# A change to a kernel

A Trainium2 kernel in raw Bass. Each change is traced through the code before it is run; then its result is given, and at the end why.

## The kernel

This version passes the check below. Parts that the changes do not touch are left out, as marked.

~~~python
from contextlib import ExitStack
import concourse.bass as bass
from concourse import mybir
P = 128
B = 16
T = 38
D = 256
NT = 5
NP = NT * P
NTOK = B * T
TPT = P // B
NH, HD = 16, 16
KD = D // P
KP = 768 // P
HID = 1024
KH = HID // P
NE, F = 16, 512
# ... lines 18 to 26 stand in the diff
PA, PW, PB, PK, PV, PR = range(6)
NV = 6
HG = 8
CW = D // HG
ST = 2 * HD * HD
ROW = HG * NV * CW
F32 = mybir.dt.float32
I32 = mybir.dt.int32
ALU = mybir.AluOpType
# ... lines 36 to 42 stand in the diff
        self.eng, self.sem, self.n = eng, sem, 0
    def __call__(self, ins):
        self.n += 1
        ins.then_inc(self.sem, 1)
        self.eng.wait_ge(self.sem, self.n)
def pipeline(eng, stages, count, unroll, peel):
    last = max(lag for _, lag in stages)
    assert peel % unroll == 0 and count % unroll == 0 and peel >= last
    for k in range(peel):
        for fn, lag in stages:
            if k >= lag:
                fn(k - lag, (k - lag) % unroll)
    with eng.Fori(peel // unroll, count // unroll) as i:
        for u in range(unroll):
            for fn, lag in stages:
                fn(i * unroll + (u - lag), (u - lag) % unroll)
    for k in range(count, count + last):
# ... lines 60 to 65 stand in the diff
            return ctx.enter_context(nc.sbuf_tensor(name, shape, dt))
        def sem(name):
            return ctx.enter_context(nc.semaphore(name))
        def dram(name, shape):
            return nc.dram_tensor(name, shape, F32, kind="Internal").ap()
        psum = ctx.enter_context(nc.psum_tensor("psum", [P, 8 * 512], F32))
        def ps(bank, lo, hi, rows=P):
            return psum[0:rows, bank * 512 + lo:bank * 512 + hi]
# ... lines 74 to 76 left out
        xs_dram = dram("xs_dram", [TRASH + P, D])
        ys_dram = dram("ys_dram", [TRASH + P, D])
        ident, tri, ones = sb("ident", [P, P]), sb("tri", [P, P]), sb("ones", [P, P])
        neghalf = sb("neghalf", [P, NH])
        cst = sb("cst", [P, NCST])
# ... lines 82 to 92 left out
        wsd = sb("wsd", [P, KF, D])
        wrt = sb("wrt", [P, KD, NE])
# ... lines 95 to 99 left out
        h_tok = sb("h_tok", [P, NT, D])
        xn_tok = sb("xn_tok", [P, NT, D])
        xnT = sb("xnT", [P, KD, B + NP])
# ... lines 103 to 107 left out
        r2 = sb("r2", [P, 10240])
# ... lines 109 to 120 left out
        wgu = carve(r1, 0, RING, KD, 2 * F)
        wdn = carve(r1, RING * KD * 2 * F, RING, KF, D)
# ... lines 123 to 145 left out
        shT = carve(r2, 0, KF, NP)
        gshT = carve(r2, 2560, NP)
        xs_tok = carve(r2, 3200, NT, D)
        xsS = carve(r2, 4480, RING, D)
        xsT = carve(r2, 5504, RING, KD, C)
        sgE = carve(r2, 6272, 2, KF * C)
        actE = carve(r2, 7040, 2, KF * C)
        ysS = carve(r2, 7808, 2, D)
        ysum = carve(r2, 8320, NT, D)
        ygat = g_tok
        ss, rn = sb("ss", [P, NH]), sb("rn", [P, NH])
        sa = sb("sa", [P, CW])
        bs = sb("bs", [P, NT, NH])
        gmu, gva, grs = sb("gmu", [P, NT, NH]), sb("gva", [P, NT, NH]), sb("grs", [P, NT, NH])
        fst = sb("fst", [P, NT, 6])
        nb, cthr, rinv = sb("nb", [P, 2, 5]), sb("cthr", [P, 2, 5]), sb("rinv", [P, 2, 5])
        lg, oh, rt1 = sb("lg", [P, NT, NE]), sb("oh", [P, NT, NE]), sb("rt1", [P, NT, NE])
        rt5 = sb("rt5", [P, 8, NT])
# ... lines 164 to 171 stand in the diff
                                                     ("emb", "tern", "rw", "cst", "mid", "late")]
        dve_step, act_step, pool_step, pe_step = [sem(f"{n}_step") for n in ("dve", "act", "pool", "pe")]
        consts_set = sem("consts_set")
        abs_sum, abs_row, abs_one, abs_all = [sem("abs_" + n) for n in ("sum", "row", "one", "all")]
        tern_ready, rows2_mm, rows2_set, bc2_mm, bc2_set = [sem(n) for n in (
            "tern_ready", "rows2_mm", "rows2_set", "bc2_mm", "bc2_set")]
        emb_mm = sem("emb_mm")
        h_ready, ve_ready, rstd_ready, xn_ready, xT_mm, xT_ready = [sem(n) for n in (
# ... lines 180 to 197 left out
            "q_mm", "q_ready", "v_mm", "v_ready", "v_out")]
        v_loaded = [sem("v_loaded0"), sem("v_loaded1")]
        qm_zero, qm_ready, sc_mm, sc_ready, nb_ready, keep_ready, exp_ready, pm_ready, rinv_ready, pn_ready = [
            sem(n) for n in ("qm_zero", "qm_ready", "sc_mm", "sc_ready", "nb_ready", "keep_ready", "exp_ready",
                             "pm_ready", "rinv_ready", "pn_ready")]
        top_step, sum_ready = sem("top_step"), sem("sum_ready")
        pt_mm, pt_ready, pv_mm, pv_ready, ot_mm, ot_ready, ao_mm = [sem(n) for n in (
            "pt_mm", "pt_ready", "pv_mm", "pv_ready", "ot_mm", "ot_ready", "ao_mm")]
# ... lines 206 to 212 stand in the diff
        x_loaded = [sem(f"x_loaded{i}") for i in range(RING)]
# ... lines 214 to 221 stand in the diff
        CHUNKS = [(j, (min(TPT, T - TPT * j)) // 2) for j in range(NT)]
        def tcol(t, v):
            return scan_in[:, bass.ds(t * (NV * CW) + v * CW, CW)].rearrange("p (h j) -> p h j", h=2)
        def along_i(v):
            return v.unsqueeze(2).broadcast_to([P, 2, HD, HD])
        def along_j(v):
            return v.unsqueeze(3).broadcast_to([P, 2, HD, HD])
        def s4(v):
            return v.rearrange("p (h i j) -> p h i j", h=2, i=HD)
        def wgu_src(e):
            return a["gate_up"][e].rearrange("(k p) n -> p k n", p=P)
        def wdn_src(e):
            return a["down"][e].rearrange("(k p) n -> p k n", p=P)
        block = ctx.enter_context(nc.Block())
        @block.sync
        def _(sp):
            def load_patches(j):
                lo, hi = max(2 * B, j * P), min(NTOK, (j + 1) * P)
# ... lines 240 to 263 left out
            sp.dma_start(cst[:], a["cst"]).then_inc(l_mid, 16)
            sp.dma_start(wat[:], a["wat"].rearrange("p (w k n) -> p w k n", w=4, k=KD)).then_inc(l_mid, 16)
            sp.dma_start(tri[:], a["tri"]).then_inc(l_late, 16)
            sp.dma_start(wsh[:], a["wsh"].rearrange("p (k n) -> p k n", k=KD)).then_inc(l_late, 16)
            sp.dma_start(wsd[:], a["wsd"].rearrange("p (k n) -> p k n", k=KF)).then_inc(l_late, 16)
            sp.dma_start(wrt[:], a["wrt"].rearrange("p (k n) -> p k n", k=KD)).then_inc(l_late, 16)
            sp.dma_start(thr[:], a["thr"].broadcast_to([P, 1])).then_inc(l_late, 16)
            def repack(j):
# ... lines 272 to 278 left out
                dst = scan_in[:, j * TPT * NV * CW:(j * TPT + steps) * NV * CW]
                sp.dma_start(dst.rearrange("p (t x) -> p t x", t=steps),
                             packed_dram[j * P:j * P + steps * B].rearrange("(t b) (h x) -> (b h) t x", b=B, h=HG))\
                  .then_inc(scan_loaded, 16)
            def fetch_o(j):
                steps = CHUNKS[j][1] * 2
                sp.wait_ge(o_copied, j * TPT // 2 + steps // 2 + 1)
                src = o_scan[:, j * TPT * CW:(j * TPT + steps) * CW].rearrange("p (t c) -> p t c", t=steps)
                sp.dma_start(o_dram[j * P:j * P + steps * B].rearrange("(t b) (h c) -> (b h) t c", b=B, h=HG), src)\
                  .then_inc(o_out, 16)
                sp.wait_ge(o_out, 16 * (j + 1))
# ... lines 290 to 300 stand in the diff
            fetch_o(0)
            repack(4)
            for j in range(1, NT):
                fetch_o(j)
            sp.wait_ge(bonus_ready, NT)
            sp.wait_ge(scan_pool, SCAN_POOL * T + 1)
            sp.wait_ge(scan_dve, SCAN_DVE * T + 2)
            def load_w(e, s):
                sp.dma_start(wgu[:, s], wgu_src(e)).then_inc(w_loaded[s], 16)
                sp.dma_start(wdn[:, s], wdn_src(e)).then_inc(w_loaded[s], 16)
            for e in range(RING):
                load_w(e, e)
            for j in range(NT):
                sp.wait_ge(v_ready, j + 1)
                sp.dma_start(v_dram[j * P:(j + 1) * P], g_tok[:, j]).then_inc(v_out, 16)
            sp.wait_ge(v_out, 16 * NT)
            v_img = v_dram[0:NTOK].rearrange("(t b) c -> b t c", b=B)
            def load_v(n, s):
                if not isinstance(n, int) or n >= 2:
# ... lines 320 to 349 stand in the diff
                sp.dma_start(out[j * P:j * P + n], xn_tok[0:n, j]).then_inc(stored, 16)
            sp.wait_ge(stored, 16 * NT)
        @block.tensor
        def _(pe):
            mm = nc.tensor.matmul
            def layer(dst, lhs, rhs, chunks, inc=None):
                for k in range(chunks):
                    ins = mm(dst, lhs(k), rhs(k), start=(k == 0), stop=(k == chunks - 1))
                return ins
# ... lines 359 to 367 left out
            def abs_row_of(i, bank, k0, kn):
                pe.wait_ge(abs_sum, i + 1)
                for k in range(kn):
                    ins = mm(ps(bank, k * P, (k + 1) * P, 1), absum[:, k0 + k:k0 + k + 1], ident[:],
                             start=True, stop=True)
                ins.then_inc(abs_row, 1)
            def abs_to_all(i, bank):
                pe.wait_ge(abs_one, i + 1)
                mm(ps(bank, 0, 1), ones[0:1, :], tern[0:1, 3 * i:3 * i + 1], start=True, stop=True)\
                    .then_inc(abs_all, 1)
            pe.wait_ge(l_emb, 16 * 6)
            for j in range(NT):
# ... lines 380 to 382 left out
                dst = ps(j % 2, 0, D)
                for k in range(KP):
                    mm(dst, xT[:, k, j * P:(j + 1) * P], tokw[:, k], start=(k == 0), stop=False)
                mm(dst, selT[0:40, j * P:(j + 1) * P], table[0:40], start=False, stop=True).then_inc(emb_mm, 1)
# ... lines 387 to 390 left out
            def project(j):
# ... lines 392 to 399 left out
                layer(ps(2 + j % 2, 0, D), lambda k: m[:, 0, k], lambda k: w4[:, 0, k], KD)
                layer(ps(2 + j % 2, D, 2 * D), lambda k: m[:, 2, k], lambda k: w4[:, 1, k], KD)
                layer(ps(4 + j % 2, 0, D), lambda k: m[:, 3, k], lambda k: w4[:, 2, k], KD)
                layer(ps(4 + j % 2, D, D + P, 64), lambda k: lora_a[:, k, 0:64], lambda k: m[:, 1, k], KD)
                layer(ps(4 + j % 2, D + P, D + 2 * P, 64), lambda k: lora_a[:, k, 64:128], lambda k: m[:, 4, k], KD)\
                    .then_inc(proj_mm, 1)
            def lora_out(j):
# ... lines 407 to 409 left out
                ins = mm(ps(6 + j % 2, 0, D), lwT[0:65, j % 2], wlb[:], start=True, stop=True)
                if j == 0:
                    ins.then_inc(o_mm, 1)
                mm(ps(6 + j % 2, D, 2 * D), laT[0:65, j % 2], alb[:], start=True, stop=True).then_inc(z_mm, 1)
            def scan_out(j):
                def pair(q, ready, slot):
# ... lines 416 to 418 left out
                    for jj in range(HD):
                        ins = mm(ps(0, 0, 2 * CW), ident[:], src[:, jj], start=(jj == 0), stop=(jj == HD - 1))
                    ins.then_inc(o_mm, 1)
                lo, n = j * TPT // 2, CHUNKS[j][1]
                with pe.Fori(0, (n - 1) // 2) as i:
# ... lines 424 to 439 left out
            def gate_hidden():
                pe.wait_ge(rT_ready, NT)
                pe.wait_ge(lora_ready, NT)
                for lo, hi in ((0, 512), (512, NP)):
                    ins = layer(psum[:, 4 * 512 + lo:4 * 512 + hi], lambda k: lora_a[:, k, P:2 * P],
                                lambda k: rT[:, k, lo:hi], KD)
                ins.then_inc(ga_mm, 1)
            def gate():
                pe.wait_ge(sg_ready, 1)
                pe.wait_ge(l_mid, 48)
                for j in range(NT):
                    if j >= 2:
                        pe.wait_ge(g_ready, j - 1)
                    mm(ps(6 + j % 2, 0, D), sgT[:, j * P:(j + 1) * P], glb[:], start=True, stop=False)
                    mm(ps(6 + j % 2, 0, D), ones[0:1, :], brow[0:1, 0], start=False, stop=True).then_inc(g_mm, 1)
# ... lines 455 to 475 left out
            for j in range(NT):
# ... lines 477 to 486 left out
                layer(ps(3 + j % 2, 0, D), lambda k: xnT[:, k, B + j * P:B + (j + 1) * P],
# ... lines 488 to 493 left out
            for m in range(KH):
# ... lines 495 to 499 left out
                if m == 5:
                    pe.wait_ge(tern_ready, 2)
                    for c, col in ((0, LN2G), (1, LN2B)):
                        ins = layer(ps(6 + c, 0, D, 1), lambda k: pvec[:, col + k:col + k + 1],
                                    lambda k: w2t[:, k], KH)
                    ins.then_inc(rows2_mm, 1)
                if m == 6:
                    pe.wait_ge(rows2_set, 1)
                    for c in range(2):
                        ins = mm(ps(6, c * D, (c + 1) * D), ones[0:1, :], row2[0:1, c], start=True, stop=True)
# ... lines 510 to 513 left out
                for lo, hi in ((0, 512), (512, NP)):
                    ins = layer(psum[:, base + lo:base + hi], lambda k: w1t[:, k, m * P:(m + 1) * P],
                                lambda k: xnT[:, k, B + lo:B + hi], KD)
# ... lines 517 to 520 left out
            for j in range(NT):
                if j >= 2:
                    pe.wait_ge(h_ready, 2 * NT + j - 1)
                layer(ps(6 + j % 2, 0, D + 1), lambda k: hgT[:, k, j * P:(j + 1) * P], lambda k: w2g[:, k], KH)
                mm(ps(6 + j % 2, 300, 301), sqT[:, 0, j * P:(j + 1) * P], ones[:, 0:1], start=True, stop=True)\
# ... lines 526 to 530 left out
            for w in range(2):
                for m in range(KD):
# ... lines 533 to 535 left out
                    for lo, hi in ((0, 512), (512, NP)):
                        ins = layer(psum[:, base + lo:base + hi], lambda k: wat[:, w, k, m * P:(m + 1) * P],
                                    lambda k: xnT[:, k, B + lo:B + hi], KD)
                    ins.then_inc(q_mm, 1)
            for j in range(NT):
                if j >= 2:
                    pe.wait_ge(v_ready, j - 1)
                layer(ps(j % 2, 0, D), lambda k: xnT[:, k, B + j * P:B + (j + 1) * P],
# ... lines 544 to 546 left out
            def plain(dst):
                mm(dst, ones[0:1, 0:64], ones[0:1, 0:1], start=True, stop=True)
            def scores(n, s):
# ... lines 550 to 552 left out
                key = [kT[:, bass.ds(n * T + half * (B * T), T)] for half in range(2)]
                for tile, (at, half) in enumerate(((0, 0), (128, 0), (256, 0), (512, 1), (640, 1))):
                    dst = ps(s, tile * T, (tile + 1) * T)
                    both = tile == 2
                    ins = mm(dst, qm[:, s, at:at + P], key[half], start=True, stop=not both)
                    if both:
                        ins = mm(dst, qm[:, s, 384:512], key[1], start=False, stop=True)
# ... lines 560 to 568 left out
            def values(n, s):
# ... lines 570 to 574 left out
                for hh in range(NH):
                    ins = mm(ps(6 + s, hh * HD, (hh + 1) * HD, T), ptS[0:T, s, hh * T:(hh + 1) * T],
# ... lines 577 to 585 left out
            pipeline(pe, [(scores, 0), (turn_probs, 2), (values, 3), (turn_out, 4)], B, 2, 4)
            pe.wait_ge(ot_ready, B)
            for j in range(NT):
                if j >= 2:
                    pe.wait_ge(h_ready, 3 * NT + j - 1)
                dst = ps(2 + j % 2, 0, D)
                for k in range(KD):
                    mm(dst, xnT[:, k, B + j * P:B + (j + 1) * P], wat[:, 3, k], start=(k == 0), stop=False)
                mm(dst, ones[0:1, :], brow[0:1, 2], start=False, stop=True).then_inc(ao_mm, 1)
            pe.wait_ge(l_late, 16 * 5)
# ... lines 596 to 614 stand in the diff
                        ins = layer(psum[:, bnk * 512 + lo:bnk * 512 + hi],
                                    lambda k: wsh[:, k, u * F + f * P:u * F + (f + 1) * P],
# ... lines 617 to 628 stand in the diff
                                              ident[0:C, 0:C])
                return ins
            def item_gu(s, u):
                for f in range(2 * KF):
                    ins = layer(ps(2 + 2 * u + f // KF, (f % KF) * C, (f % KF + 1) * C),
                                lambda k: wgu[:, s, k, f * P:(f + 1) * P], lambda k: xsT[:, s, k], KD)
                return ins
            def item_y(s, u):
                return layer(ps(6 + u, 0, D, C), lambda k: actE[:, u, k * C:(k + 1) * C],
                             lambda k: wdn[:, s, k], KF)
            def expert_T(e, s):
                pe.wait_ge(x_loaded[s], (e - s) * (16 // RING) + 16 if not isinstance(e, int) else 16 * (e // RING) + 16)
                if not isinstance(e, int) or e >= 2:
                    pe.wait_ge(ex_ready, e - 1)
                item_T(s, s % 2).then_inc(ex_mm, 1)
            def expert_gu(e, s):
                pe.wait_ge(ex_ready, e + 1)
                pe.wait_ge(w_loaded[s], (e - s) * (32 // RING) + 32 if not isinstance(e, int) else 32 * (e // RING) + 32)
                if not isinstance(e, int) or e >= 2:
                    pe.wait_ge(act_ready, e - 1)
                item_gu(s, s % 2).then_inc(gu_mm, 1)
            def expert_y(e, s):
                pe.wait_ge(act_ready, e + 1)
# ... lines 652 to 668 stand in the diff
            step = Link(act, act_step)
            for j in range(NT):
                act.wait_ge(emb_mm, j + 1)
                fn(h_tok[:, j], ps(j % 2, 0, D), ACT.Copy).then_inc(h_ready, 1)
            def turned(s, j):
                act.wait_ge(xT_mm, NT * s + j + 1)
                src = ps(j % 2, 256, 512).rearrange("p (k n) -> p k n", k=KD)
                dst = xnT[:, :, B + j * P:B + (j + 1) * P]
                if s == 1:
                    fn(dst[:, 0], src[:, 0], ACT.Identity, scale=pvec[:, LN1G:LN1G + 1], bias=pvec[:, LN1B:LN1B + 1])
                    fn(dst[:, 1], src[:, 1], ACT.Identity, scale=pvec[:, LN1G + 1:LN1G + 2],
                       bias=pvec[:, LN1B + 1:LN1B + 2]).then_inc(xT_ready, 1)
                else:
                    fn(dst, src, ACT.Copy).then_inc(xT_ready, 1)
            for j in range(NT):
                turned(0, j)
            def lora(j):
# ... lines 686 to 689 left out
                ins = fn(laT[0:64, j % 2], ps(4 + j % 2, D + P, D + 2 * P, 64), ACT.Copy)
                if j == 0:
                    ins.then_inc(o_copied, 1)
                fn(lwT[0:64, j % 2], lwT[0:64, j % 2], ACT.Copy, scale=2.0, bias=-1.0).then_inc(lora_ready, 1)
                fn(g_tok[:, j], ps(2 + j % 2, 0, D), ACT.Copy)
                fn(pack[:, j, :, PR], ps(2 + j % 2, 0, D).rearrange("p (h c) -> p h c", h=HG), ACT.Copy)
                fn(pack[:, j, :, PV], ps(4 + j % 2, 0, D).rearrange("p (h c) -> p h c", h=HG), ACT.Copy)\
                    .then_inc(rv_packed, 1)
            def gates(j):
# ... lines 699 to 705 left out
                fn(pack[:, j, :, PW], w_tok.rearrange("p (h c) -> p h c", h=HG), ACT.Copy, scale=EXP_MINUS_HALF)\
# ... lines 707 to 712 left out
            def scan_copy(j, between=None):
                def pair(q):
                    act.wait_ge(o_mm, q + 2)
                    fn(o_scan[:, bass.ds(q * (2 * CW), 2 * CW)], ps(0, 0, 2 * CW), ACT.Copy).then_inc(o_copied, 1)
                end = j * TPT // 2 + CHUNKS[j][1]
                with act.Fori(j * TPT // 2, end - 1) as q:
# ... lines 719 to 721 left out
                pair(end - 1)
            def gate_turned():
                for j in range(NT):
                    act.wait_ge(rT_mm, j + 1)
                    fn(rT[:, :, j * P:(j + 1) * P], ps(6 + j % 2, 0, 256).rearrange("p (k n) -> p k n", k=KD),
                       ACT.Copy).then_inc(rT_ready, 1)
# ... lines 728 to 730 left out
            def gate():
                for j in range(NT):
                    act.wait_ge(g_mm, j + 1)
                    fn(g_tok[:, j], ps(6 + j % 2, 0, D), ACT.Copy).then_inc(g_ready, 1)
# ... lines 735 to 760 left out
            for j in range(NT):
                act.wait_ge(yT_mm, j + 1)
                fn(xnT[:, :, B + j * P:B + (j + 1) * P],
                   ps(1 + j % 2, 256, 512).rearrange("p (k n) -> p k n", k=KD), ACT.Copy).then_inc(yT_ready, 1)
# ... lines 765 to 772 left out
            fn(bc2[:].rearrange("p r n -> p (r n)"), ps(6, 0, 2 * D), ACT.Copy).then_inc(bc2_set, 1)
            for j in range(NT):
                turned(2, j)
            for w in range(2):
                for m in range(KD):
                    base = 2 * (1 + w * KD + m if w * KD + m < 3 else 1) * 512
                    dst = qT[:, m] if w == 0 else kT[:, m * B * T:(m + 1) * B * T]
                    act.wait_ge(q_mm, w * KD + m + 1)
                    fn(dst.rearrange("p (b t) -> p b t", b=B),
                       psum[:, base:base + NTOK].rearrange("p (t b) -> p b t", b=B), ACT.Copy).then_inc(q_ready, 1)
            for j in range(NT):
                act.wait_ge(v_mm, j + 1)
                fn(g_tok[:, j], ps(j % 2, 0, D), ACT.Copy).then_inc(v_ready, 1)
            def copy_scores(n, s):
# ... lines 787 to 790 left out
                fn(scS[:, s].rearrange("p i k -> p (i k)"), ps(s, 0, 5 * T), ACT.Copy).then_inc(sc_ready, 1)
# ... lines 792 to 799 left out
            def copy_probs(n, s):
# ... lines 801 to 803 left out
                fn(ptS[0:T, s, 0:NTOK], psum[0:T, (2 + 2 * s) * 512:(2 + 2 * s) * 512 + NTOK], ACT.Copy)\
                    .then_inc(pt_ready, 1)
            def copy_o(n, s):
# ... lines 807 to 809 left out
                fn(oS[0:T, s], ps(6 + s, 0, D, T), ACT.Copy).then_inc(pv_ready, 1)
            def copy_oT(n, s):
                act.wait_ge(ot_mm, n + 1)
                for k in range(KD):
                    flat = xnT[:].rearrange("p k n -> p (k n)")
                    dst = flat[:, bass.DynSlice(n + (B + k * (B + NP)), T, step=B)]
                    ins = fn(dst, ps(6 + s, 256 + k * T, 256 + (k + 1) * T), ACT.Copy)
                ins.then_inc(ot_ready, 1)
            pipeline(act, [(copy_scores, 0), (exps, 0), (copy_probs, 2), (copy_o, 3), (copy_oT, 4)], B, 2, 4)
# ... lines 819 to 825 stand in the diff
            act.wait_ge(h_ready, 4 * NT)
            for j in range(NT):
                ins = fn(xs_tok[:, j], xn_tok[:, j], ACT.Copy, scale=rt5[:, 1, j:j + 1])
            ins.then_inc(xs_ready, 1)
            for f in range(KF):
                act.wait_ge(sh_mm, 2 * f + 1)
                if f >= 1:
                    act.wait_ge(sh_ready, f)
                fn(gshT, psum[:, 4 * 512:4 * 512 + NP], ACT.Silu).then_inc(sh_silu, 1)
            def item_xT(s, bnk=0):
                return fn(xsT[:, s], ps(bnk, 0, KD * C).rearrange("p (k n) -> p k n", k=KD), ACT.Copy)
            def expert_xT(e, s):
                act.wait_ge(ex_mm, e + 1)
                if not isinstance(e, int) or e >= RING:
                    act.wait_ge(gu_mm, e - RING + 1)
                item_xT(s, s % 2).then_inc(ex_ready, 1)
            def expert_silu(e, s):
                act.wait_ge(gu_mm, e + 1)
                if not isinstance(e, int) or e >= 2:
                    act.wait_ge(act_ready, e - 1)
                fn(sgE[:, s % 2], ps(2 + 2 * (s % 2), 0, KF * C), ACT.Silu).then_inc(silu_ready, 1)
            def expert_copy(e, s):
                act.wait_ge(y_mm, e + 1)
                if isinstance(e, int):
                    if e >= 2:
                        act.wait_ge(ys_out[s % 2], 16 * (e // 2))
# ... lines 852 to 867 stand in the diff
            step = Link(dve, dve_step)
            v.memset(ones[:], 1.0).then_inc(consts_set, 1)
            v.memset(xnT[:, :, 0:B], 0.0)
            v.memset(neghalf[:], -0.5)
            v.memset(w2g[:, :, D:D + 1], 1.0)
            v.memset(xT[:, :, 0:2 * B], 0.0)
            v.memset(xT[:, :, NTOK:NP], 0.0)
            v.memset(lwT[64:65], 1.0)
            v.memset(laT[64:65], 1.0).then_inc(consts_set, 1)
            def ternary(i, wt, k0, kn, bank):
                w, below, c = wt[:].rearrange("p k n -> p (k n)"), sr[:].rearrange("p s u x -> p (s u x)"), 3 * i
                v.tensor_reduce(absum[:, k0:k0 + kn], wt[:], X, ALU.add, apply_absolute_value=True)\
                    .then_inc(abs_sum, 1)
                dve.wait_ge(abs_row, i + 1)
                v.tensor_reduce(tern[0:1, c:c + 1], psum[0:1, bank * 512:bank * 512 + kn * P], X, ALU.add)\
# ... lines 883 to 888 left out
                step(v.tensor_scalar(w, w, tern[:, c + 2:c + 3], 0.5, ALU.mult, ALU.is_gt))
                return v.tensor_tensor(w, w, below, ALU.subtract)
            def ln_stats(s, j):
                dve.wait_ge(h_ready, NT * s + j + 1)
                step(v.bn_stats(stat[:, j], h_tok[:, j]))
# ... lines 894 to 899 left out
            def ln_apply(s, j):
                dve.wait_ge(rstd_ready, NT * s + j + 1)
                v.tensor_scalar(xn_tok[:, j], h_tok[:, j], mv[:, j, 0:1], rstd[:, j:j + 1], ALU.subtract, ALU.mult)\
# ... lines 903 to 912 left out
            def mixes(j):
                dve.wait_ge(xT_ready, j + 1)
                now = xnT[:, :, B + j * P:B + (j + 1) * P]
                if j >= 1:
                    dve.wait_ge(mix_ready, j)
                step(v.tensor_tensor(delta, xnT[:, :, j * P:(j + 1) * P], now, ALU.subtract))
# ... lines 919 to 937 left out
            def keys_norm(j):
                dve.wait_ge(sq_ready, j + 1)
                step(v.tensor_reduce(ss[:], sqk.rearrange("p (h d) -> p h d", h=NH), X, ALU.add))
# ... lines 941 to 943 left out
                dst = pack[:, j, :, PA]
                step(v.tensor_tensor(dst.rearrange("p h (o c) -> p h o c", o=2), hoc(kk),
                                     rn[:].rearrange("p (h o) -> p h o", h=HG).unsqueeze(3).broadcast_to([P, HG, 2, HD]),
                                     ALU.mult))
                v.scalar_tensor_tensor(pack[:, j, :, PB], dst, -1.0, hc(a_tok[:, j % 2]), ALU.mult, ALU.mult)\
                    .then_inc(k_packed, 1)
            def scan(j):
# ... lines 951 to 955 left out
                def step_of(q, u, lead, pair):
# ... lines 957 to 966 left out
                    v.tensor_reduce(sa[:], prod.rearrange("p (x j) -> p x j", j=HD), X, ALU.add)\
# ... lines 968 to 981 left out
                with dve.Fori(0, (n - 1) // 2) as i:
# ... lines 983 to 1013 left out
            for j in range(NT):
                dve.wait_ge(rk_ready, j + 1)
                v.tensor_reduce(bs[:, j], bonus[:, j].rearrange("p (h d) -> p h d", h=NH), X, ALU.add)\
# ... lines 1017 to 1023 left out
            for j in range(NT):
                dve.wait_ge(o_loaded, 16 * (j + 1))
                o = heads(xn_tok[:, j])
                step(v.tensor_reduce(gmu[:, j], o, X, ALU.add))
                v.scalar_tensor_tensor(o, spread(gmu[:, j]), -1.0 / HD, o, ALU.mult, ALU.add).then_inc(cen_ready, 1)
            for j in range(NT):
                dve.wait_ge(gsq_ready, j + 1)
                step(v.tensor_reduce(gva[:, j], gsq[:, j].rearrange("p (h d) -> p h d", h=NH), X, ALU.add))
# ... lines 1032 to 1042 left out
            def add_to_h(src):
                def add(j):
                    src_ap, s, n = src(j)
                    dve.wait_ge(s, n)
                    v.tensor_tensor(h_tok[:, j], h_tok[:, j], src_ap, ALU.add).then_inc(h_ready, 1)
# ... lines 1048 to 1072 left out
            def ffn_apply(j):
# ... lines 1074 to 1076 left out
                v.tensor_tensor(h_tok[:, j], h_tok[:, j], xn_tok[:, j], ALU.add).then_inc(h_ready, 1)
# ... lines 1078 to 1088 left out
            step(v.tensor_scalar(thr5[:], cst[:, C_PADROW:C_PADROW + 5], thr[:], None, ALU.add))
            def plain():
                v.memset(cell[:, 0:1], 0.0)
            def first(n, k):
# ... lines 1093 to 1096 left out
            def sum_probs(n, s):
                dve.wait_ge(pm_ready, n + 1)
                v.tensor_reduce(rinv[:, s], pm[:, s], X, ALU.add).then_inc(sum_ready, 1)
# ... lines 1100 to 1102 left out
            def topk(n, s):
# ... lines 1104 to 1106 left out
                if first(n, 1):
# ... lines 1108 to 1120 left out
                plain() if first(n, 1) else sum_probs(n - 1, 1 - s)
# ... lines 1122 to 1125 left out
                plain() if first(n, 1) else invert_sums(n - 1, 1 - s)
# ... lines 1127 to 1136 left out
            pipeline(dve, [(topk, 0)], B, 2, 2)
# ... lines 1138 to 1142 left out
            def wide(x, n=NE):
                return x.unsqueeze(2).broadcast_to([P, NT, n])
            em = cst[:, C_E:C_E + NE].unsqueeze(1).broadcast_to([P, NT, NE])
            dve.wait_ge(score_in, 1)
            step(v.tensor_reduce(rt5[:, 0], lg[:], X, ALU.max))
            step(v.tensor_tensor(rt1[:], lg[:], wide(rt5[:, 0]), ALU.is_equal))
            v.tensor_tensor(rt1[:], rt1[:], em, ALU.mult).then_inc(score_in, 1)
            dve.wait_ge(score_in, 2)
            step(v.tensor_reduce(rt5[:, 2], rt1[:], X, ALU.min))
            step(v.tensor_tensor(oh[:], em, wide(rt5[:, 2]), ALU.is_equal))
            valid = cst[:, C_VALID:C_VALID + NT]
            v.tensor_tensor(oh[:], oh[:], wide(valid), ALU.mult).then_inc(oh_ready, 1)
            dve.wait_ge(cnt_mm, 1)
            dve.wait_ge(oh_ready, 1)
            step(v.tensor_tensor(rt1[:], oh[:], ps(3, 0, NT * NE).rearrange("p (j e) -> p j e", j=NT), ALU.mult))
            step(v.tensor_reduce(rt5[:, 3], rt1[:], X, ALU.add))
            cnt = ps(3, NT * NE, (NT + 1) * NE)
            step(v.tensor_scalar(ex16[:, 0], cnt, float(C), None, ALU.is_gt))
            for m in range(2, XTRA + 1):
                step(v.scalar_tensor_tensor(ex16[:, 0], cnt, float(C * m), ex16[:, 0], ALU.is_gt, ALU.add))
            step(v.tensor_tensor_scan(ex16[:, 1], ones[:, 0:NE], ex16[:, 0], 0.0, ALU.mult, ALU.add))
            step(v.tensor_tensor(ex16[:, 2], ex16[:, 1], ex16[:, 0], ALU.subtract))
            step(v.tensor_tensor(rt1[:], oh[:], ex16[:, 2].unsqueeze(1).broadcast_to([P, NT, NE]), ALU.mult))
            step(v.tensor_reduce(rt5[:, 4], rt1[:], X, ALU.add))
            step(v.tensor_scalar(rt5[:, 4], rt5[:, 4], float(NE - 1), None, ALU.add))
            v.tensor_scalar(rt5[:, 5], rt5[:, 2], float(NE), None, ALU.add)
            step(v.tensor_scalar(rt5[:, 6], rt5[:, 3], float(C), None, ALU.is_lt))
            step(v.tensor_tensor(rt5[:, 5], rt5[:, 5], rt5[:, 4], ALU.subtract))
            step(v.tensor_tensor(rt5[:, 5], rt5[:, 5], rt5[:, 6], ALU.mult))
            step(v.tensor_tensor(rt5[:, 5], rt5[:, 5], rt5[:, 4], ALU.add))
# ... lines 1173 to 1204 stand in the diff
        @block.gpsimd
        def _(pool):
            g = nc.gpsimd
            pool.wait_ge(consts_set, 2)
            g.memset(cell[:, 1:2], 0.0).then_inc(scan_pool, 1)
            def ln_pow(s, j):
                pool.wait_ge(ve_ready, NT * s + j + 1)
                g.tensor_tensor(rstd[:, j:j + 1], ve[:, j:j + 1], neghalf[:, 0:1], ALU.pow).then_inc(rstd_ready, 1)
# ... lines 1213 to 1217 left out
            def rk(j):
                pool.wait_ge(k_packed, j + 1)
                pool.wait_ge(rv_packed, j + 1)
                dst = bonus[:, j].rearrange("p (h c) -> p h c", h=HG)
                g.tensor_tensor(dst, pack[:, j, :, PR], pack[:, j, :, PK], ALU.mult).then_inc(pool_step, 1)
                pool.wait_ge(pool_step, j + 1)
                g.tensor_tensor(bonus[:, j], bonus[:, j], rows[:, RK_], ALU.mult).then_inc(rk_ready, 1)
            def scan(j):
# ... lines 1226 to 1245 left out
                with pool.Fori(lo + 1, lo + n) as q:
# ... lines 1247 to 1281 left out
            mask = cst[:, C_HM:C_HM + HG].unsqueeze(1).unsqueeze(3).broadcast_to([P, KD, HG, T])
            def mask_q(n, s):
                if not isinstance(n, int) or n >= 2:
                    pool.wait_ge(sc_mm, n - 1)
                src = qT[:, :, bass.ds(n * T, T)].unsqueeze(2).broadcast_to([P, KD, HG, T])
                dst = qm[:, s].rearrange("p (k n) -> p k n", k=KD)[:, :, 0:HG * T]
                g.tensor_tensor(dst.rearrange("p k (h q) -> p k h q", h=HG), src, mask, ALU.mult)\
# ... lines 1289 to 1302 left out
                    mask_q(n + 2, s)
                norm_p(n, s)
            mask_q(0, 0)
            mask_q(1, 1)
            pipeline(pool, [(probs, 0)], B - 2, 2, 2)
            probs(B - 2, 0)
            probs(B - 1, 1)
            for j in range(NT):
# ... lines 1311 to 1327 stand in the diff
                    .then_inc(yg_loaded[j], 16)
def kernel(x, cls_tok, **w):
    import numpy as np
    import concourse.bacc as bacc
    from concourse import mybir as mb
    from concourse.bass_utils import run_bass_kernel_spmd
    def chunks(m):
        k, n = m.shape
# ... lines 1336 to 1343 left out
    for n in range(NTOK):
# ... lines 1345 to 1349 left out
    cst = np.zeros((P, NCST), np.float32)
    cst[NH * T - 4 * P:, C_PADROW + 4] = NEG
    cst[:, C_E:C_E + NE] = np.arange(NE) - NE
    tok = np.arange(NP).reshape(NT, P).T
    cst[:, C_VALID:C_VALID + NT] = tok < NTOK
    cst[:, C_TROW:C_TROW + NT] = np.where(tok < NTOK, 0, TRASH + tok - NTOK)
    cst[:, C_K:C_K + XTRA] = np.arange(XTRA)
    cst[:, C_HM:C_HM + HG] = np.arange(P)[:, None] // HD == np.arange(HG)
    arrays = {
        "xT": np.concatenate([chunks(patches[:, max(2 * B, j * P) - 2 * B:min(NTOK, (j + 1) * P) - 2 * B])
# ... lines 1360 to 1367 left out
        "tri": np.triu(np.ones((P, P), np.float32), 1),
        "cst": cst,
        "zero": np.zeros((P, D), np.float32),
# ... lines 1371 to 1385 left out
        "wsd": chunks(w[f1 + "w_down"].T),
# ... lines 1387 to 1392 left out
    out = nc.dram_tensor("out", [NTOK, D], F32, kind="ExternalOutput").ap()
# ... lines 1394 to 1396 left out
~~~

## The check

Each version is built for the chip and then run in the instruction-level simulator with its race detector on. The run must end, and the outputs must be finite and agree with the reference within bounds. A version can fail by a data race, a semaphore race, a deadlock, NaN or inf, wrong values, a read of memory that it has not written, or a refusal by the build. The simulator fills memory that was never written with NaN and refuses most reads of bytes that still belong to an earlier tile.

## Change 1, to the kernel above

~~~diff
--- before.py
+++ after.py
@@ -18,9 +18,9 @@
 KF = F // P
 KEEP = T // 2
 C = 80
-XTRA = NTOK // (C + 1)
+RING = 4
+XTRA = -(-(NTOK // (C + 1)) // RING) * RING
 TRASH = (NE + XTRA) * C
-RING = 4
 EPS = 1e-5
 EXP_MINUS_HALF = 0.6065306597126334
 NEG = -3.0e38
@@ -36,7 +36,7 @@
 ACT = mybir.ActivationFunctionType
 X = mybir.AxisListType.X
 MIX, LN1G, LN1B, B1, LN2G, LN2B, NPV = 0, 10, 12, 14, 22, 30, 38
-C_E, C_VALID, C_TROW, C_K, C_HM, C_PADROW, NCST = 0, 16, 21, 26, 33, 41, 46
+C_E, C_VALID, C_TROW, C_K, C_HM, C_PADROW, NCST = 0, 16, 21, 26, 34, 42, 47
 KK_, KA_, RK_, GNW, GNB = range(5)
 class Link:
     def __init__(self, eng, sem):
@@ -60,6 +60,19 @@
         for fn, lag in stages:
             if k - lag < count:
                 fn(k - lag, (k - lag) % unroll)
+def pipeline_rings(eng, stages, rings):
+    for k in range(RING):
+        for fn, lag in stages:
+            if k >= lag:
+                fn(k - lag, k - lag)
+    with eng.Fori(1, rings) as i:
+        for u in range(RING):
+            for fn, lag in stages:
+                fn(i * RING + (u - lag), (u - lag) % RING)
+    for k in range(max(lag for _, lag in stages)):
+        for fn, lag in stages:
+            if k < lag:
+                fn(rings * RING + (k - lag), (k - lag) % RING)
 def build(nc, a, out):
     with ExitStack() as ctx:
         def sb(name, shape, dt=F32):
@@ -164,8 +177,8 @@
         ex16 = sb("ex16", [P, 4, NE])
         xk = sb("xk", [P, XTRA, NE])
         slot = sb("slot", [P, NT], I32)
-        ctl = sb("ctl", [P, 8], I32)
-        ctlf = sb("ctlf", [P, 8])
+        ctl = sb("ctl", [P, NE + XTRA + 1], I32)
+        ctlf = sb("ctlf", [P, NE + XTRA + 1])
         cell = sb("cell", [P, 2])
         l_x = [sem(f"l_x{j}") for j in range(NT)]
         l_emb, l_tern, l_rw, l_cst, l_mid, l_late = [sem(f"l_{n}") for n in
@@ -206,7 +219,8 @@
         zero_out = sem("zero_out")
         lg_mm, oh_ready, score_in, score_ready, cnt_mm, slot_ready, ctl_ready = [sem(n) for n in (
             "lg_mm", "oh_ready", "score_in", "score_ready", "cnt_mm", "slot_ready", "ctl_ready")]
-        xs_ready, xs_out = sem("xs_ready"), sem("xs_out")
+        xs_ready = sem("xs_ready")
+        xs_out = [sem(f"xs_out{j}") for j in range(NT)]
         sh_mm, sh_silu, sh_ready, sd_mm, ysum_ready = [sem(n) for n in (
             "sh_mm", "sh_silu", "sh_ready", "sd_mm", "ysum_ready")]
         w_loaded = [sem(f"w_loaded{i}") for i in range(RING)]
@@ -214,8 +228,6 @@
         ex_mm, ex_ready, gu_mm, silu_ready, act_ready, y_mm, ys_ready = [sem(n) for n in (
             "ex_mm", "ex_ready", "gu_mm", "silu_ready", "act_ready", "y_mm", "ys_ready")]
         ys_out = [sem("ys_out0"), sem("ys_out1")]
-        o_w, o_x, o_xt, o_xc, o_gu, o_silu, o_act, o_y, o_yc, o_st = [sem("over_" + n) for n in (
-            "w", "x", "xt", "xc", "gu", "silu", "act", "y", "yc", "st")]
         yg_loaded = [sem(f"yg_loaded{j}") for j in range(NT)]
         res_ready, stored = sem("res_ready"), sem("stored")
         SCAN_DVE, SCAN_POOL = 6, 3
@@ -290,11 +302,10 @@
                 sp.wait_ge(xT_mm, j + 1)
                 sp.dma_start(xn_tok[0:steps * B, j], o_dram[j * P:j * P + steps * B]).then_inc(o_loaded, 16)
             repack(0)
-            for buf, first, end in ((xs_dram, 0, TRASH + P), (ys_dram, NE * C, TRASH)):
+            for buf, first, end in ((xs_dram, 0, TRASH + P), (ys_dram, NE * C, TRASH + P)):
                 for lo in range(first, end, P):
                     hi = min(lo + P, end)
                     sp.dma_start(buf[lo:hi], a["zero"][0:hi - lo]).then_inc(zero_out, 16)
-            sp.dma_start(ys_dram[TRASH:TRASH + P], a["zero"]).then_inc(o_st, 16)
             repack(1)
             repack(2)
             repack(3)
@@ -320,30 +331,23 @@
                     sp.wait_ge(pv_mm, n - 1)
                 sp.dma_start(vS[0:T, s], v_img[n]).then_inc(v_loaded[s], 16)
             pipeline(sp, [(load_v, 0)], B, 2, 2)
-            sp.wait_ge(xs_out, 16 * NT)
+            sp.wait_ge(ctl_ready, 1)
+            rings = sp.value_load(ctl[0:1, NE + XTRA:NE + XTRA + 1], min_val=NE // RING, max_val=(NE + XTRA) // RING)
+            for j in range(NT):
+                sp.wait_ge(xs_out[j], 16)
             def load_x(e, s):
                 if not isinstance(e, int) or e >= RING:
                     sp.wait_ge(ex_mm, e - RING + 1)
                 sp.dma_start(xsS[0:C, s], xs_dram[bass.ds(e * C, C)]).then_inc(x_loaded[s], 16)
             def load_next(e, s):
                 if not isinstance(e, int) or e >= RING:
+                    expert = sp.value_load(ctl[0:1, bass.ds(e, 1)], min_val=0, max_val=NE - 1)
                     sp.wait_ge(y_mm, e - RING + 1)
-                    load_w(e, s)
+                    load_w(expert, s)
             def store_y(e, s):
                 sp.wait_ge(ys_ready, e + 1)
                 sp.dma_start(ys_dram[bass.ds(e * C, C)], ysS[0:C, s % 2]).then_inc(ys_out[s % 2], 16)
-            pipeline(sp, [(load_x, 0), (load_next, 0), (store_y, 3)], NE, RING, RING)
-            sp.wait_ge(y_mm, NE)
-            sp.wait_ge(ctl_ready, 1)
-            n_over = sp.value_load(ctl[0:1, XTRA:XTRA + 1], min_val=0, max_val=XTRA)
-            with sp.Fori(0, n_over) as k:
-                e = sp.value_load(ctl[0:1, bass.ds(k, 1)], min_val=0, max_val=NE - 1)
-                sp.wait_ge(o_st, k * 16 + 16)
-                sp.dma_start(wgu[:, 0], wgu_src(e)).then_inc(o_w, 16)
-                sp.dma_start(wdn[:, 0], wdn_src(e)).then_inc(o_w, 16)
-                sp.dma_start(xsS[0:C, 0], xs_dram[bass.ds(k * C + NE * C, C)]).then_inc(o_x, 16)
-                sp.wait_ge(o_yc, k + 1)
-                sp.dma_start(ys_dram[bass.ds(k * C + NE * C, C)], ysS[0:C, 0]).then_inc(o_st, 16)
+            pipeline_rings(sp, [(load_x, 0), (load_next, 0), (store_y, 3)], rings)
             for j in range(NT):
                 sp.wait_ge(res_ready, j + 1)
                 n = min(P, NTOK - j * P)
@@ -596,19 +600,22 @@
             for j in range(NT):
                 turn(3, j)
                 pe.wait_ge(xT_ready, 3 * NT + j + 1)
-                layer(ps(6, j * NE, (j + 1) * NE), lambda k: xnT[:, k, B + j * P:B + (j + 1) * P],
+                layer(ps(7, j * NE, (j + 1) * NE), lambda k: xnT[:, k, B + j * P:B + (j + 1) * P],
                       lambda k: wrt[:, k], KD).then_inc(lg_mm, 1)
-            pe.wait_ge(oh_ready, 1)
-            for j in range(NT):
-                dst = ps(3, j * NE, (j + 1) * NE)
-                for i in range(j):
-                    mm(dst, ones[:], oh[:, i], start=(i == 0), stop=False)
-                mm(dst, tri[:], oh[:, j], start=(j == 0), stop=True)
-            layer(ps(3, NT * NE, (NT + 1) * NE), lambda k: ones[:], lambda k: oh[:, k], NT).then_inc(cnt_mm, 1)
             for f in range(KF):
+                if f == 1:
+                    pe.wait_ge(oh_ready, 1)
+                    for j in range(NT):
+                        dst = ps(3, j * NE, (j + 1) * NE)
+                        for i in range(j):
+                            mm(dst, ones[:], oh[:, i], start=(i == 0), stop=False)
+                        mm(dst, tri[:], oh[:, j], start=(j == 0), stop=True)
+                    layer(ps(3, NT * NE, (NT + 1) * NE), lambda k: ones[:], lambda k: oh[:, k], NT).then_inc(cnt_mm, 1)
                 for u in range(2):
                     n = 2 * f + u
                     bnk = (4, 6)[u]
+                    if n == 1:
+                        pe.wait_ge(score_in, 1)
                     if f >= 1:
                         pe.wait_ge(sh_ready, f)
                     for lo, hi in ((0, 512), (512, NP)):
@@ -617,12 +624,6 @@
                                     lambda k: xnT[:, k, B + lo:B + hi], KD)
                     ins.then_inc(sh_mm, 1)
             pe.wait_ge(sh_ready, KF)
-            for j in range(NT):
-                if j >= 2:
-                    pe.wait_ge(ysum_ready, j - 1)
-                layer(ps(4 + j % 2, 0, D), lambda k: shT[:, k, j * P:(j + 1) * P], lambda k: wsd[:, k], KF)\
-                    .then_inc(sd_mm, 1)
-            pe.wait_ge(ysum_ready, NT)
             def item_T(s, bnk=0):
                 for k in range(KD):
                     ins = nc.tensor.transpose(ps(bnk, k * C, (k + 1) * C), xsS[0:C, s, k * P:(k + 1) * P],
@@ -652,17 +653,14 @@
                 if not isinstance(e, int) or e >= 2:
                     pe.wait_ge(ys_ready, e - 1)
                 item_y(s, s % 2).then_inc(y_mm, 1)
-            pipeline(pe, [(expert_T, 0), (expert_gu, 1), (expert_y, 2)], NE, RING, RING)
-            pe.wait_ge(ys_ready, NE)
-            n_over = pe.value_load(ctl[0:1, XTRA:XTRA + 1], min_val=0, max_val=XTRA)
-            with pe.Fori(0, n_over) as k:
-                pe.wait_ge(o_x, k * 16 + 16)
-                item_T(0).then_inc(o_xt, 1)
-                pe.wait_ge(o_xc, k + 1)
-                pe.wait_ge(o_w, k * 32 + 32)
-                item_gu(0, 0).then_inc(o_gu, 1)
-                pe.wait_ge(o_act, k + 1)
-                item_y(0, 0).then_inc(o_y, 1)
+            pe.wait_ge(ctl_ready, 1)
+            rings = pe.value_load(ctl[0:1, NE + XTRA:NE + XTRA + 1], min_val=NE // RING, max_val=(NE + XTRA) // RING)
+            pipeline_rings(pe, [(expert_T, 0), (expert_gu, 1), (expert_y, 2)], rings)
+            for j in range(NT):
+                if j >= 2:
+                    pe.wait_ge(ysum_ready, j - 1)
+                layer(ps(4 + j % 2, 0, D), lambda k: shT[:, k, j * P:(j + 1) * P], lambda k: wsd[:, k], KF)\
+                    .then_inc(sd_mm, 1)
         @block.scalar
         def _(act):
             fn = nc.scalar.activation
@@ -819,7 +817,7 @@
             for j in range(NT):
                 turned(3, j)
             act.wait_ge(lg_mm, NT)
-            fn(lg[:].rearrange("p j e -> p (j e)"), ps(6, 0, NT * NE), ACT.Copy).then_inc(score_in, 1)
+            fn(lg[:].rearrange("p j e -> p (j e)"), ps(7, 0, NT * NE), ACT.Copy).then_inc(score_in, 1)
             act.wait_ge(score_in, 2)
             fn(rt5[:, 1], rt5[:, 0], ACT.Sigmoid).then_inc(score_ready, 1)
             act.wait_ge(score_ready, 1)
@@ -852,16 +850,9 @@
                 else:
                     act.wait_ge(ys_out[s % 2], (e - s % 2) * 8)
                 fn(ysS[0:C, s % 2], ps(6 + s % 2, 0, D, C), ACT.Copy).then_inc(ys_ready, 1)
-            pipeline(act, [(expert_xT, 0), (expert_silu, 1), (expert_copy, 2)], NE, RING, RING)
-            act.wait_ge(ys_out[0], 8 * NE)
-            n_over = act.value_load(ctl[0:1, XTRA:XTRA + 1], min_val=0, max_val=XTRA)
-            with act.Fori(0, n_over) as k:
-                act.wait_ge(o_xt, k + 1)
-                item_xT(0).then_inc(o_xc, 1)
-                act.wait_ge(o_gu, k + 1)
-                fn(sgE[:, 0], ps(2, 0, KF * C), ACT.Silu).then_inc(o_silu, 1)
-                act.wait_ge(o_y, k + 1)
-                fn(ysS[0:C, 0], ps(6, 0, D, C), ACT.Copy).then_inc(o_yc, 1)
+            act.wait_ge(ctl_ready, 1)
+            rings = act.value_load(ctl[0:1, NE + XTRA:NE + XTRA + 1], min_val=NE // RING, max_val=(NE + XTRA) // RING)
+            pipeline_rings(act, [(expert_xT, 0), (expert_silu, 1), (expert_copy, 2)], rings)
         @block.vector
         def _(dve):
             v = nc.vector
@@ -1173,32 +1164,32 @@
             step(v.scalar_tensor_tensor(rt5[:, 5], rt5[:, 5], float(C), rt5[:, 3], ALU.mult, ALU.add))
             step(v.tensor_tensor(rt5[:, 5], rt5[:, 5], valid, ALU.mult))
             v.tensor_tensor(slot[:], rt5[:, 5], cst[:, C_TROW:C_TROW + NT], ALU.add).then_inc(slot_ready, 1)
+            v.tensor_scalar(ctlf[:, 0:NE], cst[:, C_E:C_E + NE], float(NE), None, ALU.add)
             step(v.tensor_tensor(xk[:], ex16[:, 1].unsqueeze(1).broadcast_to([P, XTRA, NE]),
                                  cst[:, C_K:C_K + XTRA].unsqueeze(2).broadcast_to([P, XTRA, NE]), ALU.is_le))
-            step(v.tensor_reduce(ctlf[:, 0:XTRA], xk[:], X, ALU.add))
-            step(v.tensor_scalar(ctlf[:, 0:XTRA], ctlf[:, 0:XTRA], float(NE - 1), None, ALU.min))
-            v.tensor_copy(ctlf[:, XTRA:XTRA + 1], ex16[:, 1, NE - 1:NE])
-            step(v.tensor_copy(ctl[:, 0:XTRA], ctlf[:, 0:XTRA]))
-            v.tensor_copy(ctl[:, XTRA:XTRA + 1], ctlf[:, XTRA:XTRA + 1]).then_inc(ctl_ready, 1)
+            step(v.tensor_reduce(ctlf[:, NE:NE + XTRA], xk[:], X, ALU.add))
+            step(v.tensor_scalar(ctlf[:, NE:NE + XTRA], ctlf[:, NE:NE + XTRA], float(NE - 1), None, ALU.min))
+            total, rings = ex16[:, 1, NE - 1:NE], ctlf[:, NE + XTRA:NE + XTRA + 1]
+            step(v.tensor_scalar(rings, total, 0.0, float(NE // RING), ALU.is_gt, ALU.add))
+            for m in range(RING, XTRA, RING):
+                step(v.scalar_tensor_tensor(rings, total, float(m), rings, ALU.is_gt, ALU.add))
+            v.tensor_copy(ctl[:], ctlf[:]).then_inc(ctl_ready, 1)
             for f in range(KF):
                 dve.wait_ge(sh_silu, f + 1)
                 dve.wait_ge(sh_mm, 2 * f + 2)
                 v.tensor_tensor(shT[:, f], gshT, psum[:, 6 * 512:6 * 512 + NP], ALU.mult).then_inc(sh_ready, 1)
-            for j in range(NT):
-                dve.wait_ge(sd_mm, j + 1)
-                v.tensor_tensor(ysum[:, j], h_tok[:, j], ps(4 + j % 2, 0, D), ALU.add).then_inc(ysum_ready, 1)
             def expert_act(e, s):
                 dve.wait_ge(silu_ready, e + 1)
                 if not isinstance(e, int) or e >= 2:
                     dve.wait_ge(y_mm, e - 1)
                 v.tensor_tensor(actE[:, s % 2], sgE[:, s % 2], ps(3 + 2 * (s % 2), 0, KF * C), ALU.mult)\
                     .then_inc(act_ready, 1)
-            pipeline(dve, [(expert_act, 0)], NE, RING, RING)
-            dve.wait_ge(y_mm, NE)
-            n_over = dve.value_load(ctl[0:1, XTRA:XTRA + 1], min_val=0, max_val=XTRA)
-            with dve.Fori(0, n_over) as k:
-                dve.wait_ge(o_silu, k + 1)
-                v.tensor_tensor(actE[:, 0], sgE[:, 0], ps(3, 0, KF * C), ALU.mult).then_inc(o_act, 1)
+            dve.wait_ge(ctl_ready, 1)
+            rings = dve.value_load(ctl[0:1, NE + XTRA:NE + XTRA + 1], min_val=NE // RING, max_val=(NE + XTRA) // RING)
+            pipeline_rings(dve, [(expert_act, 0)], rings)
+            for j in range(NT):
+                dve.wait_ge(sd_mm, j + 1)
+                v.tensor_tensor(ysum[:, j], h_tok[:, j], ps(4 + j % 2, 0, D), ALU.add).then_inc(ysum_ready, 1)
             for j in range(NT):
                 dve.wait_ge(yg_loaded[j], 16)
                 v.tensor_tensor(xn_tok[:, j], ysum[:, j], ygat[:, j], ALU.add).then_inc(res_ready, 1)
@@ -1311,17 +1302,15 @@
                 ln_pow(3, j)
             pool.wait_ge(slot_ready, 1)
             pool.wait_ge(xs_ready, 1)
-            n_zero = -(-(TRASH + P) // P) + -(-(TRASH - NE * C) // P)
+            n_zero = -(-(TRASH + P) // P) + -(-(TRASH + P - NE * C) // P)
             pool.wait_ge(zero_out, 16 * n_zero)
             for j in range(NT):
                 g.indirect_dma_start(xs_dram, bass.IndirectOffsetOnAxis(slot[:, j:j + 1], 0), xs_tok[:, j], None)\
-                    .then_inc(xs_out, 16)
-                pool.wait_ge(xs_out, 16 * (j + 1))
+                    .then_inc(xs_out[j], 16)
             pool.wait_ge(ctl_ready, 1)
-            n_over = pool.value_load(ctl[0:1, XTRA:XTRA + 1], min_val=0, max_val=XTRA)
-            pool.wait_ge(ys_out[0], 8 * NE)
-            pool.wait_ge(ys_out[1], 8 * NE)
-            pool.wait_ge(o_st, n_over * 16 + 16)
+            rings = pool.value_load(ctl[0:1, NE + XTRA:NE + XTRA + 1], min_val=NE // RING, max_val=(NE + XTRA) // RING)
+            for half in range(2):
+                pool.wait_ge(ys_out[half], rings * (8 * RING))
             g.tensor_tensor(cell[:, 1:2], neghalf[:, 0:1], neghalf[:, 0:1], ALU.add)
             for j in range(NT):
                 g.indirect_dma_start(ygat[:, j], None, ys_dram, bass.IndirectOffsetOnAxis(slot[:, j:j + 1], 0))\
~~~

### Trace

1. Hunks in order.
- XTRA becomes 8 and TRASH becomes 1920.
- `cst` columns from C_HM on move by one.
- `pipeline_rings` is new.
- `ctl` and `ctlf` grow to 25 columns.
- `xs_out` becomes five semaphores; the `over_*` ones go.
- Zero fills of `ys_dram` now reach TRASH + P.
- SP: one dynamic pipeline, with the expert read from `ctl`.
- PE: logits go to bank 7, the count matmuls move into f == 1, a `score_in` wait is added, and the `sd` layers move behind the experts.
- ACT, DVE and Pool read `rings`. DVE builds the new table and its `ysum` loop moves last. Pool drops its wait between scatters.

2. Constants. NTOK = 608 and 608 // 81 = 7, rounded to 8. TRASH = 24·80 = 1920. C_K covers 26..33, C_HM 34..41, C_PADROW 42..46, NCST 47. The host fills by name, so the columns agree.

3. Table. `ctlf[:, 0:NE]` is cst E + 16 = 0..15. Columns 16..23 count inclusive sums ≤ k, capped at 15. Column 24 is 4 + (total > 0) + (total > 4), since `range(4, 8, 4)` gives only m = 4. Totals 0, 3, 7 give rings 4, 5, 6, so 16, 20, 24 items, matching max_val 6. Is the first `tensor_scalar`, which carries no increment, finished when `tensor_copy(ctl[:], ctlf[:])` reads it? Several `step` waits on later DVE instructions lie between, and the Trainium skill calls the VectorE queue strict FIFO and says one intervening DVE op removes the stale read. The last `step` covers the rings column.

4. `pipeline_rings` with rings = 4. The prologue runs k = 0..3 with integer e. The loop runs i = 1..3. PE at i = 1, u = 0: T(4, 0), gu(3, 3), y(2, 2). At i = 3, u = 3: T(15), gu(14), y(13). The epilogue: k = 0 gives gu(15, 3) and y(14, 2), k = 1 gives y(15, 3). SP has lag 3: the epilogue stores 13, 14, 15 with s = 1, 2, 3. DVE has lag 0 and no epilogue. Every item runs once.

5. Wait values. x_loaded[s] at e = 4i + s is 4·4i + 16 = 16(i + 1): one load per ring. w_loaded gives 32(i + 1): two loads. For gu(3, 3) seen from i = 1, e − s = 0 gives 32. ACT's copy at e = 6 waits ys_out[0] ≥ 48, the stores of 0, 2, 4. At e = 7, s % 2 = 1 also gives 48. Pool waits rings·32 per half: two stores per ring and half, so 128 at four rings and 192 at six. All agree.

6. Slots. `load_next(e)` waits y_mm ≥ e − 3, so item e − 4 has finished with both weight buffers. `load_x` waits ex_mm ≥ e − 3. Could SP block PE? y(e − 4) needs loads only up to e − 2 and copies backed by stores long since issued; at trip e SP has issued stores to e − 4. No cycle. `ctl[0:1, bass.ds(e, 1)]` reaches 23 of 25 columns. `xs_dram` rows reach 1920 of 2048.

7. Logits in bank 7. Earlier owners are the attention outputs in banks 6 and 7, finished by `pe.wait_ge(ot_ready, B)`. The shared up half at base 6·512 spans 640 columns, so it enters bank 7 at n = 1. Could it overwrite logits ACT still reads? `if n == 1: pe.wait_ge(score_in, 1)` is met only by ACT's copy out of bank 7, because DVE's increment of the same semaphore follows its own wait for 1. At n = 0 only banks 4 and 5 are written.

8. Count matmuls at f == 1. They need oh_ready, which comes from DVE after ACT's logits copy; neither needs sh_ready. They are issued before `pe.wait_ge(sh_ready, f)`. DVE waits cnt_mm, finishes the tables, then enters its sh loop. ACT's first Silu needs sh_mm ≥ 1, already given. No cycle. Bank 3 is next written by item_gu, behind sh_ready ≥ KF, which DVE raises after reading the counts.

9. `sd` behind the experts. It writes banks 4 and 5, which odd items use for gate and up. The last odd item's y waits act_ready for that item, so the DVE read of bank 5 and the Silu read of bank 4 are over. shT occupies r2 0..2559; xsS, xsT, sgE, actE and ysS start at 4480 or above, so it survives. ysum at 8320..9599 is free. h_tok is not written in between on the printed lines. The sd/ysum handshake is unchanged.

10. Zero fill. xs has 2048/128 = 16 transfers, ys has (2048 − 1280)/128 = 6. n_zero = 16 + 6 = 22, the same count. SP's stores into extra rows follow xs_out, which follows Pool's full zero_out wait. Rows of the pad tokens in `ys_dram`, 1920..1951, stay zero. Extra rows of unused items in a partial ring are zero inputs and yield zero.

11. Scatters. Five indirect DMAs now fly together into `xs_dram`. Do they collide? Real tokens have unique rows (item base plus rank), and pad tokens get TRASH + tok − 608, each different, so no row repeats. The Trainium skill says DMAs on one engine are not ordered, but disjoint rows need no order. Each has its own semaphore, and SP waits 16 on all five before load_x. Whether the detector judges an indirect write by actual rows or by the whole tensor is not shown.

12. Control values. Each engine, DVE included, waits ctl_ready before its value_load, and rings × 4 after the loop is plain register arithmetic. SP loads four experts per body. SBUF growth is under 300 bytes per partition.

13. Weighing. Counts, banks, slots and queue order close. The riskiest new access is the set of unserialised scatters, held by unique slot rows and by `sp.wait_ge(xs_out[j], 16)`. The remaining doubt is a conservative race report there. The forecast is a pass.

Verdict before the run: it passes the check (chance of passing: 80 in 100).

### Result

The version failed with a data race.

~~~text
RaceCondition: Single-core race (core 0)
READ(r2) without proper synchronization with prior op WRITE(r2) which is DVE instruction #1103, but this READ is only synchronized with DVE instructions through #1102.
Prior Instruction I-4027 : DVE TensorTensor wait:S[sd_mm]>=4 out=[dt.float32@r2_set+9088:[[10240, 128], [1, 256]]] in=[dt.float32@h_tok_set+768:[[1280, 128], [1, 256]], dt.float32@psum_set+2560:[[4096, 128], [1, 256]]] op=AluOpType.add  update:S[ysum_ready]++1
Current Instruction I-4037 : DVE TensorTensor wait:S[yg_loaded3]>=16 out=[dt.float32@xn_tok_set+768:[[1280, 128], [1, 256]]] in=[dt.float32@r2_set+9088:[[10240, 128], [1, 256]], dt.float32@g_tok_set+768:[[1280, 128], [1, 256]]] op=AluOpType.add  update:S[res_ready]++1
~~~

## Trying a fix

The reader I-4037 is the final add for j = 3, behind `yg_loaded[3]`; it reads `ysum[:, 3]`, r2 offset 8320 + 3·256 = 9088. The writer I-4027 is the moved DVE add for j = 3, DVE instruction #1103. The reader is synchronized only through #1102, the add for j = 2. That is what the handshake gives: PE's layer for j = 4 waits `ysum_ready` ≥ 3, and DVE's wait for `sd_mm` ≥ 5 brings that back. The adds for j = 3 and 4 have no such return path, and the gather semaphores do not depend on `ysum`. Before the change, `pe.wait_ge(ysum_ready, NT)` stood before the expert pipeline, whose results DVE waited on. Removing it while moving the loops last set the race off. A repair must make DVE wait for all five of its own `ysum_ready` increments before the final loop; a wait on PE would not reach DVE. The other printed new DVE reads, of `ctlf` and `ctl`, follow `step` or `ctl_ready`.

~~~diff
--- before.py
+++ after.py
@@ -1191,4 +1191,5 @@
                 dve.wait_ge(sd_mm, j + 1)
                 v.tensor_tensor(ysum[:, j], h_tok[:, j], ps(4 + j % 2, 0, D), ALU.add).then_inc(ysum_ready, 1)
+            dve.wait_ge(ysum_ready, NT)
             for j in range(NT):
                 dve.wait_ge(yg_loaded[j], 16)
~~~

The five increments of `ysum_ready` come from the five adds just before the wait, so it counts exactly NT and covers the writes for j = 3 and 4. It cannot deadlock: PE needs only `ysum_ready` ≥ 3 for its last layer, and nothing raises the semaphore later. No memory is added. The read for j = 4 is cured too. What remains is a fault in the final stores or in values, neither of which shows in the printed lines. Chance of passing: 93 in 100.

The patched version ran through, but was refused by a rule of the check.

~~~text
negative_wait: it waits on a semaphore against a negative constant, or a register that may be negative, for which a chip waits for ever: leave such a wait out: ['Activation_tmp_2600', 'Activation_tmp_2604', 'Activation_tmp_2607', 'PE_tmp_1921', 'PE_tmp_1940', 'PE_tmp_1943', 'SP_tmp_407', 'SP_tmp_419']
~~~

### A second try, on top of the first

The race is gone and the patched version ran through; a second fault that it hid now shows. The message names registers, not lines, so the place is inferred. Taking `rings` as possibly 0, the epilogue's `rings * RING + (k - lag)` gives waits for 4r−1, 4r−2 and 4r−3 on PE; for 4r−1, 4r−2 and 8·(4r−2) on ACT; and for 4r−2 and 4r−1 on SP. Those are 3, 3 and 2 distinct registers, exactly the counts listed. DVE has no epilogue and is not listed, so the loop from 1 is likely accepted, and `min_val` does not appear to count. A repair must give non-negative waits even at 0. Counting the rings after the first does so: the items are i·4 + 4 + (u − lag) and r·4 + 4 + (k − lag), at least 1. The table, five loads and Pool's total must change together.

~~~diff
--- before.py
+++ after.py
@@ -66,12 +66,12 @@
             if k >= lag:
                 fn(k - lag, k - lag)
-    with eng.Fori(1, rings) as i:
+    with eng.Fori(0, rings) as i:
         for u in range(RING):
             for fn, lag in stages:
-                fn(i * RING + (u - lag), (u - lag) % RING)
+                fn(i * RING + (RING + u - lag), (u - lag) % RING)
     for k in range(max(lag for _, lag in stages)):
         for fn, lag in stages:
             if k < lag:
-                fn(rings * RING + (k - lag), (k - lag) % RING)
+                fn(rings * RING + (RING + k - lag), (k - lag) % RING)
 def build(nc, a, out):
     with ExitStack() as ctx:
@@ -333,5 +333,5 @@
             pipeline(sp, [(load_v, 0)], B, 2, 2)
             sp.wait_ge(ctl_ready, 1)
-            rings = sp.value_load(ctl[0:1, NE + XTRA:NE + XTRA + 1], min_val=NE // RING, max_val=(NE + XTRA) // RING)
+            rings = sp.value_load(ctl[0:1, NE + XTRA:NE + XTRA + 1], min_val=NE // RING - 1, max_val=(NE + XTRA) // RING - 1)
             for j in range(NT):
                 sp.wait_ge(xs_out[j], 16)
@@ -655,5 +655,5 @@
                 item_y(s, s % 2).then_inc(y_mm, 1)
             pe.wait_ge(ctl_ready, 1)
-            rings = pe.value_load(ctl[0:1, NE + XTRA:NE + XTRA + 1], min_val=NE // RING, max_val=(NE + XTRA) // RING)
+            rings = pe.value_load(ctl[0:1, NE + XTRA:NE + XTRA + 1], min_val=NE // RING - 1, max_val=(NE + XTRA) // RING - 1)
             pipeline_rings(pe, [(expert_T, 0), (expert_gu, 1), (expert_y, 2)], rings)
             for j in range(NT):
@@ -852,5 +852,5 @@
                 fn(ysS[0:C, s % 2], ps(6 + s % 2, 0, D, C), ACT.Copy).then_inc(ys_ready, 1)
             act.wait_ge(ctl_ready, 1)
-            rings = act.value_load(ctl[0:1, NE + XTRA:NE + XTRA + 1], min_val=NE // RING, max_val=(NE + XTRA) // RING)
+            rings = act.value_load(ctl[0:1, NE + XTRA:NE + XTRA + 1], min_val=NE // RING - 1, max_val=(NE + XTRA) // RING - 1)
             pipeline_rings(act, [(expert_xT, 0), (expert_silu, 1), (expert_copy, 2)], rings)
         @block.vector
@@ -1171,5 +1171,5 @@
             step(v.tensor_scalar(ctlf[:, NE:NE + XTRA], ctlf[:, NE:NE + XTRA], float(NE - 1), None, ALU.min))
             total, rings = ex16[:, 1, NE - 1:NE], ctlf[:, NE + XTRA:NE + XTRA + 1]
-            step(v.tensor_scalar(rings, total, 0.0, float(NE // RING), ALU.is_gt, ALU.add))
+            step(v.tensor_scalar(rings, total, 0.0, float(NE // RING - 1), ALU.is_gt, ALU.add))
             for m in range(RING, XTRA, RING):
                 step(v.scalar_tensor_tensor(rings, total, float(m), rings, ALU.is_gt, ALU.add))
@@ -1186,5 +1186,5 @@
                     .then_inc(act_ready, 1)
             dve.wait_ge(ctl_ready, 1)
-            rings = dve.value_load(ctl[0:1, NE + XTRA:NE + XTRA + 1], min_val=NE // RING, max_val=(NE + XTRA) // RING)
+            rings = dve.value_load(ctl[0:1, NE + XTRA:NE + XTRA + 1], min_val=NE // RING - 1, max_val=(NE + XTRA) // RING - 1)
             pipeline_rings(dve, [(expert_act, 0)], rings)
             for j in range(NT):
@@ -1310,7 +1310,7 @@
                     .then_inc(xs_out[j], 16)
             pool.wait_ge(ctl_ready, 1)
-            rings = pool.value_load(ctl[0:1, NE + XTRA:NE + XTRA + 1], min_val=NE // RING, max_val=(NE + XTRA) // RING)
+            rings = pool.value_load(ctl[0:1, NE + XTRA:NE + XTRA + 1], min_val=NE // RING - 1, max_val=(NE + XTRA) // RING - 1)
             for half in range(2):
-                pool.wait_ge(ys_out[half], rings * (8 * RING))
+                pool.wait_ge(ys_out[half], rings * (8 * RING) + 8 * RING)
             g.tensor_tensor(cell[:, 1:2], neghalf[:, 0:1], neghalf[:, 0:1], ALU.add)
             for j in range(NT):
~~~

The table now gives 3, 4 or 5, so the loop and epilogue cover the same 16, 20 or 24 items with unchanged slots. The lowest operands at 0 are 1 for the e − 1 and e − 3 waits, 2 for SP's `ys_ready` and 16 for `ys_out`. Pool still waits 128 to 192 per half. The largest `ctl` index is 4·4 + 7 = 23. The risk is that the inference from register counts is wrong, or that bounds are taken inclusively. Chance of passing: 88 in 100.

The patched version passed the check.

The last run bears out both causes; the patched version was not run on a chip, and one run does not exercise every ring count. `dve.wait_ge(ysum_ready, NT)` is a real order and removes the race that the detector reported, holding back even the first final add. Try 1's "must" was too strict: a wait for `ysum_ready` ≥ j + 1 before each final add would cover each read as well. The recount leaves the operands of the waits as they were and makes their sign provable, so the second try changes no order and no value waited for: it only quiets the check. Try 1's forecast that the remaining risk was "in the final stores or in values" was false: `pipeline_rings` held it.

## Why change 1 failed

The detector accepts a DVE read only behind a wait or an explicit drain that implies the earlier DVE write complete; its message says that this READ is only synchronized with DVE instructions through #1102. Before the change, `dve.wait_ge(silu_ready, e + 1)` carried PE's full wait back to DVE.

The second rule stands in the refusal: a register in a wait must not be one that may be negative. The waits after the loop were positive in every real case, since `rings` is at least 4. That floor was not credited to them, and the count after the first ring does not need it.

On a chip, the Trainium skill's VectorE page measures that one intervening DVE op removes the stale read. Here four stand between write 3 and read 3, so by that page only the checker objects (not run).

The trace in hindsight. Step 9 went wrong. It ends "The sd/ysum handshake is unchanged", although the diff deletes `pe.wait_ge(ysum_ready, NT)` and step 1 never lists that deletion. Step 9 checked space and banks, but not the new neighbour on the same engine, the loop that reads `ysum[:, j]`.

Step 3 asked the right same-engine question for `ctlf` and is sound because later `step` waits cover the earlier instruction. The intervening-op measurement it also cites is a chip fact, which does not satisfy the detector, and the question was not repeated for `ysum`.

Step 12 called `rings` × 4 after the loop "plain register arithmetic". It did not ask whether the check can bound the waits made from it, and a rule of the check refused those waits after the second run. The patched version makes that bound visible. Step 13 put the remaining doubt on the scatters, which neither message names. The counts in steps 4, 5, 6 and 10 hold on recount.

To carry over. When a change moves a producing loop next to its consumer on the same DVE queue, or deletes another engine's wait on the producer's semaphore, recount which writes the remaining waits prove complete, the last two slots of a double-buffered handshake above all. When a trip count becomes a register, write every wait computed from it so that it stays non-negative even if that register is 0.
